# Attention constants hoisted to kernel-lifetime SBUF and set in the preparation block; two normalisation buffers moved into unused node columns

A Trainium2 kernel in raw Bass, reviewed for correctness before it was run.

## The reference

~~~python
import numpy as np
import jax
import jax.numpy as jnp
def _softmax(x, axis=-1):
    return jax.nn.softmax(x, axis=axis)
def _gelu(x):
    return jax.nn.gelu(x, approximate=True)
def _silu(x):
    return jax.nn.silu(x)
def _sigmoid(x):
    return jax.nn.sigmoid(x)
def _layernorm(x, axis=-1, eps=1e-05):
    m = jnp.mean(x, axis=axis, keepdims=True)
    v = jnp.var(x, axis=axis, keepdims=True)
    return (x - m) / jnp.sqrt(v + eps)
def _scatter_add(tgt, idx, src, axis=0):
    return tgt.at[idx].add(src)
def _segment_sum(src, seg, n):
    return jax.ops.segment_sum(src, seg, n)
kernel_name = 'mk_sandwich_d1_jaxref_r8_cef3d3'
def setup_inputs(seed: int=0):
    np.random.seed(seed)
    _w = jnp.asarray
    def _L0_attn_setup():
        import jax, jax.numpy as jnp
        import numpy as np
        B, L, D = (4, 1024, 128)
        KD = 1024
        key = jax.random.key(seed)
        k1, k2, k3 = jax.random.split(key, 3)
        u = jax.random.normal(k1, (B, L, D), dtype=jnp.float32)
        k = jax.random.normal(k2, (D, KD), dtype=jnp.float32)
        skip = jax.random.normal(k3, (D,), dtype=jnp.float32)
        return {'u': u, 'k': k, 'skip': skip}
    _L0_attn_in = _L0_attn_setup()
    def _L0_ffn_setup():
        import jax, jax.numpy as jnp
        import numpy as np
        NUM_NOD = 6
        MAX_PREV = 5
        NUM_EDGE = 20
        D = 128
        H = 8
        LN_EPS = 1e-06
        def _layernorm(x, g, b):
            mu = jnp.mean(x, axis=-1, keepdims=True)
            var = jnp.mean(jnp.square(x - mu), axis=-1, keepdims=True)
            return (x - mu) * jax.lax.rsqrt(var + LN_EPS) * g + b
        def _mha(q, k, v, wq, wk, wv, wo):
            B, S, d = q.shape
            dh = d // H
            qh = (q @ wq).reshape(B, S, H, dh)
            kh = (k @ wk).reshape(B, S, H, dh)
            vh = (v @ wv).reshape(B, S, H, dh)
            scores = jnp.einsum('bqhd,bkhd->bhqk', qh, kh) / jnp.sqrt(jnp.asarray(dh, q.dtype))
            attn = jax.nn.softmax(scores, axis=-1)
            ctx = jnp.einsum('bhqk,bkhd->bqhd', attn, vh).reshape(B, S, d)
            return ctx @ wo
        key = jax.random.key(seed)
        ks = jax.random.split(key, 12)
        B, S = (8, 128)
        scale = 1.0 / np.sqrt(D)
        return {'inputs': jax.random.normal(ks[0], (B, S, D), jnp.float32), 'ew': jax.random.uniform(ks[1], (NUM_NOD, 3), jnp.float32), 'act_w': jax.random.uniform(ks[2], (NUM_NOD,), jnp.float32), 'We': jax.random.normal(ks[3], (NUM_EDGE, D, D), jnp.float32) * scale, 'be': jnp.zeros((NUM_EDGE, D), jnp.float32), 'Wq': jax.random.normal(ks[4], (NUM_NOD, D, D), jnp.float32) * scale, 'Wk': jax.random.normal(ks[5], (NUM_NOD, D, D), jnp.float32) * scale, 'Wv': jax.random.normal(ks[6], (NUM_NOD, D, D), jnp.float32) * scale, 'Wo': jax.random.normal(ks[7], (NUM_NOD, D, D), jnp.float32) * scale, 'ln_g': jnp.ones((D,), jnp.float32), 'ln_b': jnp.zeros((D,), jnp.float32)}
    _L0_ffn_in = _L0_ffn_setup()
    _d = {'L0_attn_u': _L0_attn_in['u'], 'L0_attn_k': _L0_attn_in['k'], 'L0_attn_skip': _L0_attn_in['skip'], 'L0_ffn_ew': _L0_ffn_in['ew'], 'L0_ffn_act_w': _L0_ffn_in['act_w'], 'L0_ffn_We': _L0_ffn_in['We'], 'L0_ffn_be': _L0_ffn_in['be'], 'L0_ffn_Wq': _L0_ffn_in['Wq'], 'L0_ffn_Wk': _L0_ffn_in['Wk'], 'L0_ffn_Wv': _L0_ffn_in['Wv'], 'L0_ffn_Wo': _L0_ffn_in['Wo'], 'L0_ffn_ln_g': _L0_ffn_in['ln_g'], 'L0_ffn_ln_b': _L0_ffn_in['ln_b']}
    _x0 = _d['L0_attn_u']
    _d['L0_attn_u'] = jax.random.normal(jax.random.fold_in(jax.random.key(seed), 1), (16, 256, 128), dtype=_x0.dtype)
    del _x0
    return _d
def reference(L0_attn_u, L0_attn_k, L0_attn_skip, L0_ffn_ew, L0_ffn_act_w, L0_ffn_We, L0_ffn_be, L0_ffn_Wq, L0_ffn_Wk, L0_ffn_Wv, L0_ffn_Wo, L0_ffn_ln_g, L0_ffn_ln_b):
    def _L0_attn_ref(u, k, skip):
        import jax, jax.numpy as jnp
        import numpy as np
        B, L, D = (4, 1024, 128)
        KD = 1024
        u_t = jnp.transpose(u, (0, 2, 1))
        L_ = u_t.shape[-1]
        n = 2 * L_
        u_f = jnp.fft.rfft(u_t, n=n)
        v_f = jnp.fft.rfft(k[:, :L_], n=n)
        y = jnp.fft.irfft(u_f * v_f[None], n=n)[..., :L_]
        y = y + u_t * skip[None, :, None]
        return jnp.transpose(y, (0, 2, 1))
    def _L0_ffn_ref(inputs, ew, act_w, We, be, Wq, Wk, Wv, Wo, ln_g, ln_b):
        import jax, jax.numpy as jnp
        import numpy as np
        NUM_NOD = 6
        MAX_PREV = 5
        NUM_EDGE = 20
        D = 128
        H = 8
        LN_EPS = 1e-06
        def _layernorm(x, g, b):
            mu = jnp.mean(x, axis=-1, keepdims=True)
            var = jnp.mean(jnp.square(x - mu), axis=-1, keepdims=True)
            return (x - mu) * jax.lax.rsqrt(var + LN_EPS) * g + b
        def _mha(q, k, v, wq, wk, wv, wo):
            B, S, d = q.shape
            dh = d // H
            qh = (q @ wq).reshape(B, S, H, dh)
            kh = (k @ wk).reshape(B, S, H, dh)
            vh = (v @ wv).reshape(B, S, H, dh)
            scores = jnp.einsum('bqhd,bkhd->bhqk', qh, kh) / jnp.sqrt(jnp.asarray(dh, q.dtype))
            attn = jax.nn.softmax(scores, axis=-1)
            ctx = jnp.einsum('bhqk,bkhd->bqhd', attn, vh).reshape(B, S, d)
            return ctx @ wo
        nodes = {-1: inputs}
        lind = 0
        for c in range(NUM_NOD):
            nsrc = min(c + 1, MAX_PREV)
            snode = c - nsrc
            eq, ek, ev = (lind + nsrc - 1, lind, lind + nsrc // 2)
            in_q, in_k, in_v = (c - 1, snode, snode + nsrc // 2)
            q = ew[c, 0] * (nodes[in_q] @ We[eq] + be[eq])
            k = ew[c, 1] * (nodes[in_k] @ We[ek] + be[ek])
            v = ew[c, 2] * (nodes[in_v] @ We[ev] + be[ev])
            o = _mha(q, k, v, Wq[c], Wk[c], Wv[c], Wo[c])
            nodes[c] = act_w[c] * o + q
            lind += nsrc
        out = nodes[NUM_NOD - 1]
        return _layernorm(out, ln_g, ln_b)
    x = L0_attn_u
    x = x + _layernorm(_L0_attn_ref(_layernorm(x, axis=-1), L0_attn_k, L0_attn_skip), axis=-1)
    x = x + _layernorm(_L0_ffn_ref(_layernorm(x, axis=-1), L0_ffn_ew, L0_ffn_act_w, L0_ffn_We, L0_ffn_be, L0_ffn_Wq, L0_ffn_Wk, L0_ffn_Wv, L0_ffn_Wo, L0_ffn_ln_g, L0_ffn_ln_b), axis=-1)
    return x
_drawn_inputs = setup_inputs
def setup_inputs(seed=0):
    import zlib
    import numpy as np
    out = dict(_drawn_inputs(seed))
    spreads = {'L0_ffn_be': (0.0, 0.1), 'L0_ffn_ln_g': (1.0, 0.2), 'L0_ffn_ln_b': (0.0, 0.1)}
    factors = {'L0_ffn_Wq': 197.984, 'L0_ffn_Wk': 192.94}
    for name, (base, spread) in spreads.items():
        noise = np.random.default_rng([zlib.crc32(name.encode()), seed]).standard_normal(out[name].shape)
        drawn = base * np.exp(spread * noise) if base else spread * noise
        out[name] = jnp.asarray(drawn.astype(out[name].dtype))
    for name, factor in factors.items():
        out[name] = (out[name] * factor).astype(out[name].dtype)
    return out
~~~

## The kernel before

This version passed the check below.

Parts that the change does not touch are left out, as marked.

~~~python
import numpy as np
import concourse.bass as bass
from concourse import mybir
from contextlib import ExitStack
F32 = mybir.dt.float32
BF16 = mybir.dt.bfloat16
ALU = mybir.AluOpType
ACT = mybir.ActivationFunctionType
AX = mybir.AxisListType
P = 128
D = 128
BATCH, SEQ = 16, 256
TILES = SEQ // P
HEADS, DH = 8, 16
NODES, MAX_PREV = 6, 5
GROUP = 4
GROUPS = BATCH // GROUP
GT = GROUP * TILES
DFT = 2 * P
UNITS = NODES * BATCH
PAIRS = 7
STACK = PAIRS * DH
SHIFT = 3
HALF = HEADS // 2
def edges():
    lind, out = 0, []
    for c in range(NODES):
        nsrc = min(c + 1, MAX_PREV)
        first = c - nsrc
        out.append(((c - 1, first, first + nsrc // 2), (lind + nsrc - 1, lind, lind + nsrc // 2)))
        lind += nsrc
    return out
EDGES = edges()
PLACE = {-1: 0, 0: 1, 1: 2, 2: 3, 3: 4, 4: 4, 5: 0}
PLACES = 5
def transforms():
    n = np.arange(DFT)[:, None]
    f = np.arange(P)[None, :]
    re = np.cos(2 * np.pi * n * f / DFT)
    im = -np.sin(2 * np.pi * n * f / DFT)
    im[:, 0] = 0.0
    nyquist = (-1.0) ** n[:, 0]
    im_n, re_n = im.copy(), re.copy()
# ... lines 44 to 50 left out
MATS = 10
# ... lines 52 to 63 left out
def build(nc, u, k, skip, ew, act_w, We, be, Wq, Wk, Wv, Wo, ln_g, ln_b, dft, out):
    ctx = ExitStack()
    with ctx:
        def sb(name, shape, dt=F32):
            return ctx.enter_context(nc.sbuf_tensor(name, shape, dt))
        def sem(name):
            return ctx.enter_context(nc.semaphore(name))
        node = sb("node", [P, PLACES, BATCH * SEQ])
        x1 = sb("x1", [P, GROUPS, GT * D])
        w_q = sb("w_q", [P, NODES, D])
        w_qh = sb("w_qh", [P, NODES, D])
        w_kh = sb("w_kh", [P, NODES, D])
        w_v = sb("w_v", [P, NODES, D])
        w_o = sb("w_o", [P, NODES, D])
        b_q = sb("b_q", [P, NODES])
        b_k = sb("b_k", [P, NODES])
        b_v = sb("b_v", [P, NODES, D])
        ident = sb("ident", [P, P])
        ident16 = sb("ident16", [P, P], BF16)
        gain = sb("gain", [P, D])
        offset = sb("offset", [P, D])
        scratch = nc.dram_tensor("parts_scratch", (2, 2, 3, DH, HEADS, SEQ), BF16, kind="Internal").ap()
        prepare(nc, locals())
        attend(nc, locals())
        finish(nc, locals())
class Norms:
    def __init__(self, nc, c, name, tiles, eps):
        sb = lambda n, s: c.enter_context(nc.sbuf_tensor(f"{name}_{n}", s, F32))
        sem = lambda n: c.enter_context(nc.semaphore(f"{name}_{n}"))
        self.nc, self.tiles, self.eps = nc, tiles, eps
        self.stats, self.mv = sb("stats", [P, 2, tiles, 6]), sb("mv", [P, 2, tiles, 2])
        self.var, self.root, self.inv, self.t, self.bias = (sb(n, [P, 2, tiles]) for n in ("var", "root", "inv", "t", "bias"))
        self.step = sem("step")
        self.var_ready = sem("var_ready")
        self.root_ready = sem("root_ready")
        self.inv_ready = sem("inv_ready")
        self.applied = sem("applied")
        self.steps = 0
    def link(self, dve, ins):
        self.steps += 1
# ... lines 104 to 126 left out
    link(nc.vector.tensor_scalar(t, t, -0.5, 1.5, ALU.mult, ALU.add))
    link(nc.vector.tensor_tensor(inv, inv, t, ALU.mult))
    nc.vector.scalar_tensor_tensor(out=norm.bias[:, s], in0=norm.mv[:, s, :, 0], scalar=-1.0, in1=inv,
                                   op0=ALU.mult, op1=ALU.mult).then_inc(norm.inv_ready, 1)
def apply_norm(norm, act, g, out, tile):
    act.wait_ge(norm.inv_ready, g + 1)
    s = g % 2
    for i in range(norm.tiles):
        norm.nc.scalar.activation(out(i), tile(i), ACT.Identity, scale=norm.inv[:, s, i:i + 1],
                                  bias=norm.bias[:, s, i:i + 1]).then_inc(norm.applied, 1)
def prepare(nc, v):
    k, skip, ew, act_w, We, be = v["k"], v["skip"], v["ew"], v["act_w"], v["We"], v["be"]
    w_q, w_qh, w_kh, w_v, w_o, b_q, b_k, b_v = (v[n] for n in ("w_q", "w_qh", "w_kh", "w_v", "w_o", "b_q", "b_k", "b_v"))
    ident, ident16, x1, node = v["ident"], v["ident16"], v["x1"], v["node"]
    FOLDS = 2 * NODES
    EDGE_COUNT = sum(min(c + 1, MAX_PREV) for c in range(NODES))
    CHUNK = FOLDS // GROUPS
    ROUNDS = GROUPS + 3
    with ExitStack() as c:
        sb = lambda n, s, dt=F32: c.enter_context(nc.sbuf_tensor(n, s, dt))
        sem = lambda n: c.enter_context(nc.semaphore(n))
        we_kv = sb("we_kv", [P, FOLDS, D])
        w_kv = sb("w_kv", [P, FOLDS, D])
        w_q_in = sb("w_q_in", [P, NODES, D])
        w_k_in = sb("w_k_in", [P, NODES, D])
        we_t = sb("we_t", [P, CHUNK, D])
        be_rows = sb("be_rows", [EDGE_COUNT, D])
        be_t = sb("be_t", [P, EDGE_COUNT])
        b_kv = sb("b_kv", [P, FOLDS])
        b_rep = sb("b_rep", [P, NODES, P])
        ones = sb("ones", [P, P])
        ew_b = sb("ew_b", [P, NODES * 3])
        act_b = sb("act_b", [P, NODES])
        mats = sb("mats", [P, MATS, P])
        coef = sb("coef", [P, 6, D])
        k_in = sb("k_in", [P, SEQ])
        skip_in = sb("skip_in", [P, 1])
        k_t = sb("k_t", [P, TILES, D])
        un = sb("un", [P, 2, GT, D])
        uf = sb("uf", [P, 2, 4, GROUP * D])
        ny = sb("ny", [P, 2, GT, D])
        n1 = sb("n1", [P, 2, GT, D])
        prod = [node[:, 1 + 2 * i:3 + 2 * i, :].rearrange("p a f -> p (a f)")[:, 0:12 * GROUP * D].rearrange(
            "p (n f) -> p n f", n=12) for i in range(2)]
        bank = [c.enter_context(nc.psum_tensor(f"bank{i}", [P, 512], F32)) for i in range(8)]
        turn_bank, y_bank, fold_in, fold_out = bank[0:2], bank[2:6], bank[6], bank[7]
        n_x, n_y, n_1 = Norms(nc, c, "nx", GT, 1e-5), Norms(nc, c, "ny_", GT, 1e-5), Norms(nc, c, "n1_", GT, 1e-5)
        k_loaded, mats_loaded, x_loaded = sem("k_loaded"), sem("mats_loaded"), [sem(f"x_loaded{g}") for g in range(GROUPS)]
        small, loaded = sem("small_loaded"), sem("weights_loaded")
        zeroed, ident_ready, skip_added = sem("zeroed"), sem("ident_ready"), sem("skip_added")
        kt_written, kt_ready, spectra_written, coef_ready = sem("kt_written"), sem("kt_ready"), sem("spectra_written"), sem("coef_ready")
        turn_written, turn_read = sem("turn_written"), sem("turn_read")
        prod_dve, prod_pool, y_written, x1_added = sem("prod_dve"), sem("prod_pool"), sem("y_written"), sem("x1_added")
        wk_turned, be_written, be_ready, bkv_ready, rep_ready = sem("wk_turned"), sem("be_written"), sem("be_ready"), sem("bkv_ready"), sem("rep_ready")
        t_written, t_ready, w_written, w_drained = sem("t_written"), sem("t_ready"), sem("w_written"), sem("w_drained")
        bias_written, bias_ready, done = sem("bias_written"), sem("bias_ready"), sem("done")
        block = c.enter_context(nc.Block())
        xg = v["u"].rearrange("(g b) (t l) d -> g t l b d", b=GROUP, t=TILES)
        tiles = lambda a, s: lambda i: a[:, s, i, :]
        x1g = x1[:, :, :].rearrange("p g (i d) -> p g i d", d=D)
        LOADED, SMALL = 16 * (3 * NODES + 4), 16 * 5
        def by_head(row):
            return row.rearrange("p o (h e) -> p e (o h)", h=HEADS)
        def by_width(row):
            return row.rearrange("p o (e h) -> p e (o h)", h=HEADS)
        def y_tile(g):
            return lambda i: y_bank[2 * (g % 2) + i // GROUP][:, (i % GROUP) * D:(i % GROUP + 1) * D]
        def turn_use(r, i):
            return 4 * min(r, GROUPS) + 2 * max(r - 3, 0) + i
        TERMS = [(0, 0, INV_R), (1, 1, NEG_R), (0, 1, INV_I), (1, 2, INV_I),
                 (0, 3, INV_R), (1, 4, NEG_R), (0, 4, INV_I), (1, 5, INV_I),
                 (2, 0, INV_R), (3, 1, NEG_R), (2, 1, INV_I), (3, 2, INV_I)]
        ON_POOL = (1, 3, 5, 7, 9, 11)
        @block.sync
        def _(sp):
            sp.dma_start(k_in[:, :], k[:, 0:SEQ]).then_inc(k_loaded, 16)
            sp.dma_start(skip_in[:, :], skip.rearrange("(d o) -> d o", o=1)).then_inc(k_loaded, 16)
            for g in range(GROUPS):
                for t in range(TILES):
                    sp.dma_start(x1g[:, g, t * GROUP:(t + 1) * GROUP, :], xg[g, t]).then_inc(x_loaded[g], 16)
                if g == 0:
                    sp.dma_start(mats[:, :, :], v["dft"]).then_inc(mats_loaded, 16)
# ... lines 209 to 222 left out
        def products(eng, engine, g, mine, signal):
            eng.wait_ge(turn_read, turn_use(g, 4))
            if g >= 2:
                eng.wait_ge(y_written, 2 * (g - 1))
            of = lambda ap: ap.rearrange("p (b d) -> p b d", d=D)
            for n in mine:
                a, b, _ = TERMS[n]
                engine.tensor_tensor(of(prod[g % 2][:, n]), of(uf[:, g % 2, a]),
                                     coef[:, b:b + 1, :].to_broadcast([P, GROUP, D]), ALU.mult).then_inc(signal, 1)
        @block.gpsimd
        def _(pool):
            nc.gpsimd.memset(ident[:, :], 0.0).then_inc(zeroed, 1)
            nc.gpsimd.memset(ones[:, :], 1.0).then_inc(zeroed, 1)
            pool.wait_ge(zeroed, 2)
            nc.gpsimd.affine_select(out=ident[:, :], in_=ident[:, :], compare_op=ALU.not_equal, fill=1.0, base=0,
                                    pattern=[[-1, P]], channel_multiplier=1).then_inc(ident_ready, 1)
            pool.wait_ge(ident_ready, 1)
            nc.gpsimd.tensor_copy(ident16[:, :], ident[:, :]).then_inc(done, 1)
            pool.wait_ge(coef_ready, 2)
            for g in range(GROUPS):
                products(pool, nc.gpsimd, g, ON_POOL, prod_pool)
        def turn_weights(dve):
            dve.wait_ge(loaded, LOADED)
            for n in range(NODES):
                nc.vector.tensor_copy(by_width(w_kv[:, 2 * n:2 * n + 1, :]), by_head(w_k_in[:, n:n + 1, :])).then_inc(wk_turned, 1)
            for n in range(NODES):
                nc.vector.tensor_scalar(by_width(w_qh[:, n:n + 1, :]), by_head(w_q_in[:, n:n + 1, :]), float(DH) ** -0.5, None,
                                        ALU.mult).then_inc(done, 1)
        def scale_biases(dve):
            dve.wait_ge(be_written, 1)
            nc.vector.tensor_copy(be_t[:, :], fold_out[:, 0:EDGE_COUNT]).then_inc(be_ready, 1)
            dve.wait_ge(be_ready, 1)
            dve.wait_ge(small, SMALL)
            for n in range(NODES):
                _, (eq, ek, ev) = EDGES[n]
                nc.vector.tensor_tensor(b_q[:, n:n + 1], be_t[:, eq:eq + 1], ew_b[:, 3 * n:3 * n + 1], ALU.mult).then_inc(done, 1)
                for j, e in enumerate((ek, ev)):
# ... lines 260 to 269 left out
        def _(dve):
# ... lines 271 to 285 left out
            for r in range(1, ROUNDS - 1):
# ... lines 287 to 303 left out
                if r >= 2:
                    g = r - 2
                    dve.wait_ge(n_y.applied, GT * (g + 1))
                    nc.vector.tensor_tensor(x1g[:, g], x1g[:, g], ny[:, g % 2], ALU.add).then_inc(x1_added, 1)
                    dve.wait_ge(x1_added, g + 1)
                    row_variances(n_1, dve, g, tiles(x1g, g))
# ... lines 310 to 315 left out
        def _(act):
# ... lines 317 to 331 left out
            for r in range(ROUNDS):
# ... lines 333 to 353 left out
                if r >= 3:
                    for i in range(2):
                        use = turn_use(r, (4 if r < GROUPS else 0) + i)
                        act.wait_ge(turn_written, use + 1)
                        at = GT * P * (r - 3) + 512 * i
                        nc.scalar.copy(node[:, PLACE[-1], at:at + 512], turn_bank[use % 2][:, :]).then_inc(turn_read, 1)
                if 2 <= r < 2 + GROUPS:
                    row_roots(n_1, act, r - 2)
# ... lines 362 to 369 left out
        def _(pe):
# ... lines 371 to 383 left out
            for r in range(ROUNDS):
# ... lines 385 to 393 left out
                if 2 <= r < 2 + GROUPS:
                    g = r - 2
                    if g >= 2:
                        pe.wait_ge(n_y.applied, GT * (g - 1))
                    for t, (first, end) in enumerate(((0, 4), (4, 12))):
                        pool_share = len([n for n in ON_POOL if n < end])
                        pe.wait_ge(prod_pool, len(ON_POOL) * g + pool_share)
                        pe.wait_ge(prod_dve, (len(TERMS) - len(ON_POOL)) * g + end - pool_share)
                        for n in range(first, end):
                            last = nc.tensor.matmul(y_bank[2 * (g % 2) + t][:, :], mats[:, TERMS[n][2], :], prod[g % 2][:, n],
                                                    start=(n == first), stop=(n == end - 1))
                        last.then_inc(y_written, 1)
                if r < GROUPS:
                    for i in range(4):
                        t, m, use = i // 2, (RE0, IN0)[i % 2], turn_use(r, i)
                        pe.wait_ge(n_x.applied, GT * r + GROUP * (t + 1))
                        if use >= 2:
                            pe.wait_ge(turn_read, use - 1)
                        nc.tensor.matmul(turn_bank[use % 2][:, :], mats[:, m, :],
                                         un[:, r % 2, GROUP * t:GROUP * (t + 1)].rearrange("p b d -> p (b d)"),
                                         start=True, stop=True).then_inc(turn_written, 1)
                if r == 1:
                    pe.wait_ge(small, SMALL)
                    nc.tensor.transpose(fold_out[:, 0:EDGE_COUNT], be_rows[:, :], ident[0:EDGE_COUNT, 0:EDGE_COUNT]).then_inc(be_written, 1)
                if r >= 3:
                    g = r - 3
                    pe.wait_ge(n_1.applied, GT * (g + 1))
                    for i in range(2):
                        use = turn_use(r, (4 if r < GROUPS else 0) + i)
                        pe.wait_ge(turn_read, use - 1)
                        for b in range(2):
                            for t in range(TILES):
                                col = (b * TILES + t) * P
                                last = nc.tensor.transpose(turn_bank[use % 2][:, col:col + P],
                                                           n1[:, g % 2, t * GROUP + 2 * i + b, :], ident[:, :])
                        last.then_inc(turn_written, 1)
                if folds:
# ... lines 431 to 437 left out
                        last = nc.tensor.matmul(fold_out[:, (i % CHUNK) * D:(i % CHUNK + 1) * D], we_t[:, i % CHUNK, :], w_kv[:, i, :],
                                                start=True, stop=True)
                    last.then_inc(w_written, 1)
                if r == ROUNDS - 2:
                    pe.wait_ge(bkv_ready, FOLDS)
                    pe.wait_ge(rep_ready, NODES)
                    for n in range(4):
                        last = nc.tensor.matmul(fold_in[:, n * D:(n + 1) * D], b_rep[:, n, :], w_kv[:, 2 * n + 1, :], start=True, stop=True)
                    last.then_inc(bias_written, 1)
                    pe.wait_ge(w_drained, FOLDS)
                    for n in range(NODES):
                        nc.tensor.matmul(fold_out[:, 2 * D + n:2 * D + n + 1], w_kv[:, 2 * n, :], b_kv[:, 2 * n:2 * n + 1], start=True, stop=True)
                    for n in range(4, NODES):
                        last = nc.tensor.matmul(fold_out[:, (n - 4) * D:(n - 3) * D], b_rep[:, n, :], w_kv[:, 2 * n + 1, :], start=True, stop=True)
                    last.then_inc(bias_written, 1)
def attend(nc, v):
    node, ident, ident16 = v["node"], v["ident"], v["ident16"]
    w_q, w_qh, w_kh, w_v, w_o, b_q, b_k, b_v = (v[n] for n in ("w_q", "w_qh", "w_kh", "w_v", "w_o", "b_q", "b_k", "b_v"))
    scratch = v["scratch"]
    SLOTS = 4
    DELAY = 2
    ONES_FROM = STACK // 32 * 32
    with ExitStack() as c:
        sb = lambda n, s, dt=F32: c.enter_context(nc.sbuf_tensor(n, s, dt))
        ps = lambda n, s, dt=F32: c.enter_context(nc.psum_tensor(n, s, dt))
        sem = lambda n: c.enter_context(nc.semaphore(n))
        qs = [sb(f"qs{i}", [STACK + SHIFT, HEADS, SEQ], BF16) for i in range(SLOTS)]
        ks = [sb(f"ks{i}", [STACK + SHIFT, HEADS, SEQ], BF16) for i in range(SLOTS)]
        parts = [sb(n, [P, 3, SEQ], BF16) for n in ("q_parts", "k_parts")]
        rest = [sb(n, [P, SEQ]) for n in ("q_rest", "k_rest")]
        v_src = [sb(f"v_src{i}", [P, SEQ]) for i in range(2)]
        values = [sb(f"values{i}", [P, TILES, HEADS, 2 * DH]) for i in range(SLOTS)]
        probs = sb("probs", [P, HEADS, TILES * SEQ])
        neg_max = sb("neg_max", [P, 2, HALF * TILES])
        max_rest = sb("max_rest", [P, 2, HALF * TILES])
        max_parts = sb("max_parts", [P, 2, SHIFT, HALF * TILES], BF16)
        max_rows = [sb(f"max_rows{i}", [SHIFT * HALF * TILES, P], BF16) for i in range(2)]
        ctx_t = sb("ctx_t", [P, 2, SEQ])
        zeros = sb("zeros", [P, SEQ])
        recip = sb("recip", [P, TILES * HEADS])
        ctx_n = sb("ctx_n", [P, TILES, HEADS, DH])
        ctx_nt = sb("ctx_nt", [P, SEQ])
        bank_a = [ps(f"bank_a{i}", [P, 512]) for i in range(2)]
        bank_b = [ps(f"bank_b{i}", [P, 512]) for i in range(2)]
        bank_c = ps("bank_c", [P, 512])
        bank_j = [ps(f"bank_j{i}", [P, 512]) for i in range(3)]
        JOBS = {"q": 0, "k": 0, "m1": 3, "qh": 0, "v": 0, "t1": 4, "m0": 2, "t2": 4, "o": 4}
        ORDER = list(JOBS)
        written = {j: sem(f"{j}_written") for j in JOBS}
        drained = {j: sem(f"{j}_drained") for j in JOBS}
        a_written, a_drained, b_written, exp_done = sem("a_written"), sem("a_drained"), sem("b_written"), sem("exp_done")
        pv_done, ctx_drained = sem("pv_done"), sem("ctx_drained")
        hi_ready = {"qh": sem("q_hi_ready"), "k": sem("k_hi_ready")}
        mid_ready = {"qh": sem("q_mid_ready"), "k": sem("k_mid_ready")}
        lo_ready = {"qh": sem("q_lo_ready"), "k": sem("k_lo_ready")}
        saved = {"qh": sem("q_saved"), "k": sem("k_saved")}
        stacked = {j: [sem(f"{j}_stacked{i}") for i in range(2)] for j in ("qh", "k")}
        max_step, max_ready = sem("max_step"), [sem(f"max_ready{i}") for i in range(2)]
        max_stacked = [sem(f"max_stacked{i}") for i in range(2)]
        src_ready, recip_ready, ones_ready = sem("src_ready"), sem("recip_ready"), sem("ones_ready")
        zeros_ready = sem("zeros_ready")
        SLOT = {"k": 1, "qh": 0}
        TENSOR = {"qh": 0, "k": 1}
        def bank_free(eng, job, s):
            at = ORDER.index(job)
            for back in range(3, 1000, 3):
                steps, other = 0, at - back
                while other < 0:
                    other, steps = other + len(ORDER), steps + 1
                unit = s.back(steps + JOBS[ORDER[other]])
                if unit.exists and not (unit.reg is None and unit.base >= UNITS):
                    eng.wait_ge(drained[ORDER[other]], unit.count(1, 1))
                    return
                if s.base - steps < 0 and s.reg is None:
                    return
        def columns(c_, unit):
            b = Step(unit.base - BATCH * c_, unit.reg)
            return b.count(SEQ)
        def at(place, c_, unit):
            start = columns(c_, unit)
            if isinstance(start, int):
                return node[:, place, start:start + SEQ]
            return node[:, place, bass.ds(start, SEQ)]
        def pe_projection(pe, job, s, c_):
            u = s
# ... lines 523 to 529 left out
            elif job == "k":
                ins = nc.tensor.matmul(b[:, 0:SEQ], w_kh[:, c_, :], at(PLACE[k_from], c_, u), start=True, stop=True)
            elif job == "qh":
                pe.wait_ge(drained["q"], u.count(1, 1))
                ins = nc.tensor.matmul(b[:, 0:SEQ], w_qh[:, c_, :], at(PLACE[c_], c_, u), start=True, stop=True)
            else:
                pe.wait_ge(src_ready, u.count(1, 1))
                for t in range(TILES):
                    ins = nc.tensor.matmul(b[:, t * D:(t + 1) * D], v_src[u.base % 2][:, t * P:(t + 1) * P], w_v[:, c_, :],
                                           start=True, stop=True)
            ins.then_inc(written[job], 1)
        def pe_scores(pe, u, h):
            q_, k_ = qs[u.base % SLOTS], ks[u.base % SLOTS]
            if h == 0:
                pe.wait_ge(stacked["qh"][u.base % 2], u.count(32, 32, per=2))
                pe.wait_ge(stacked["k"][u.base % 2], u.count(48, 48, per=2))
            n = u.count(8, h - 1)
            if u.reg is not None or u.base * 8 + h >= 2:
                pe.wait_ge(a_drained, n)
            for t in range(TILES):
                ins = nc.tensor.matmul(bank_a[h % 2][:, t * SEQ:(t + 1) * SEQ], q_[0:STACK, h, t * P:(t + 1) * P],
                                       k_[0:STACK, h, :], start=True, stop=True)
            ins.then_inc(a_written, 1)
        def pe_shifted(pe, u, h):
            q_, k_ = qs[u.base % SLOTS], ks[u.base % SLOTS]
            if h % HALF == 0:
                pe.wait_ge(max_stacked[h // HALF], u.count(16, 16))
# ... lines 557 to 562 left out
        def pe_values(pe, u, half):
# ... lines 564 to 567 left out
            for t in range(TILES):
                for j in range(HALF):
                    h = HALF * half + j
                    ins = nc.tensor.matmul(bank_c[32 * j:32 * j + 32, half * SEQ:(half + 1) * SEQ],
                                           values[u.base % SLOTS][:, t, h, :], probs[:, h, t * SEQ:(t + 1) * SEQ],
                                           start=(t == 0), stop=(t == TILES - 1), skip_group_check=True)
            ins.then_inc(pv_done, 1)
        def pe_shift_rows(pe, s, half):
# ... lines 576 to 578 left out
            pe.wait_ge(max_ready[half], u.count(1, 1))
            n = SHIFT * HALF * TILES
            nc.tensor.transpose(bank_j[ORDER.index(job) % 3].bitcast(BF16)[0:n, 0:P],
                                max_parts[:, half].rearrange("p s m -> p (s m)"), ident16[:, :]).then_inc(written[job], 1)
# ... lines 583 to 711 left out
        def dve_step(dve, s, cs):
            p, a, b, e = s, s.back(2), s.back(3), s.back(4)
            for h in range(HEADS):
# ... lines 715 to 718 left out
                if h == 4 and e.exists:
                    dve.wait_ge(written["t1"], e.count(1, 1))
                    t1 = bank_j[ORDER.index("t1") % 3][:, :].rearrange("p (m w) -> p m w", w=2 * DH)
                    nc.vector.reciprocal(recip[:, :].rearrange("p (m o) -> p m o", o=1), t1[:, :, DH:DH + 1]).then_inc(recip_ready, 1)
                    dve.wait_ge(recip_ready, e.count(1, 1))
                    if s.reg is not None or e.base >= 1:
                        dve.wait_ge(written["t2"], e.count(1))
# ... lines 726 to 730 left out
                if h == 3 and p.exists:
                    dve.wait_ge(written["v"], p.count(1, 1))
                    if s.reg is not None or p.base >= SLOTS:
                        dve.wait_ge(pv_done, p.count(2, -2 * SLOTS + 2))
                    src = bank_j[ORDER.index("v") % 3][:, 0:SEQ].rearrange("p (t h e) -> p t h e", t=TILES, h=HEADS)
                    bias = b_v[:, cs[0]:cs[0] + 1, :].rearrange("p o (h e) -> p o h e", h=HEADS)
# ... lines 737 to 739 left out
                if h == 7 and e.exists:
                    dve.wait_ge(written["o"], e.count(1, 1))
                    dst = at(PLACE[cs[4]], cs[4], e)
                    nc.vector.tensor_tensor(dst, bank_j[ORDER.index("o") % 3][:, 0:SEQ], dst, ALU.add).then_inc(drained["o"], 1)
        def pool_split(pool, job, u):
            t = TENSOR[job]
            pool.wait_ge(drained[job], u.count(1, 1))
            nc.gpsimd.tensor_tensor(parts[t][:, 1, :], rest[t][:, :], zeros[:, :], ALU.add).then_inc(mid_ready[job], 1)
            pool.wait_ge(mid_ready[job], u.count(1, 1))
            nc.gpsimd.tensor_tensor(parts[t][:, 2, :], rest[t][:, :], parts[t][:, 1, :], ALU.subtract).then_inc(lo_ready[job], 1)
        def pool_split_max(pool, u, half):
            pool.wait_ge(a_drained, u.count(8, HALF * (half + 1)))
            if u.reg is not None or u.base >= 1:
                pool.wait_ge(written[f"m{half}"], u.count(1))
            m = max_parts[:, half]
            n = 6 * half
            nc.gpsimd.tensor_tensor(m[:, 0], neg_max[:, half], zeros[:, 0:HALF * TILES], ALU.add).then_inc(max_step, 1)
            pool.wait_ge(max_step, u.count(6, 3 * half + 1))
            nc.gpsimd.tensor_tensor(max_rest[:, half], neg_max[:, half], m[:, 0], ALU.subtract).then_inc(max_step, 1)
            pool.wait_ge(max_step, u.count(6, 3 * half + 2))
            nc.gpsimd.tensor_tensor(m[:, 1], max_rest[:, half], zeros[:, 0:HALF * TILES], ALU.add).then_inc(max_step, 1)
            pool.wait_ge(max_step, u.count(6, 3 * half + 3))
            nc.gpsimd.tensor_tensor(m[:, 2], max_rest[:, half], m[:, 1], ALU.subtract).then_inc(max_ready[half], 1)
        def pool_step(pool, s, cs):
            p, a = s, s.back(2)
            if p.exists:
                c_ = cs[0]
                v_from = EDGES[c_][0][2]
                if v_from >= 0:
                    pool.wait_ge(drained["o"], p.back(BATCH * (c_ - v_from)).count(1, 1))
                if s.reg is not None or p.base >= 2:
                    pool.wait_ge(written["v"], p.count(1, -1))
                nc.gpsimd.tensor_tensor(v_src[p.base % 2][:, :], at(PLACE[v_from], c_, p), zeros[:, :], ALU.add).then_inc(src_ready, 1)
                pool_split(pool, "k", p)
            if a.exists:
                pool_split_max(pool, a, 0)
            if p.exists:
                pool_split(pool, "qh", p)
            if a.exists:
                pool_split_max(pool, a, 1)
        def sp_save(sp, job, u):
            t = TENSOR[job]
            sp.wait_ge(lo_ready[job], u.count(1, 1))
            dst = scratch[u.base % 2, t]
            sp.dma_start(dst.rearrange("s e h q -> (e h) s q"), parts[t][:, :, :]).then_inc(saved[job], 16)
        def sp_stack(sp, job, u):
            t = TENSOR[job]
            src = scratch[u.base % 2, t].rearrange("s e h q -> s e (h q)")
            dst = (qs, ks)[t][u.base % SLOTS]
            sp.wait_ge(saved[job], u.count(16, 16))
            if job == "qh":
                chunks = [(2, src.rearrange("s e f -> (s e) f")), (1, src[0:1])]
            else:
                chunks = [(3, src[0:1]), (3, src[1:2]), (1, src[2:3])]
            row = 0
            for times, part in chunks:
                rows = times * (DH if job == "k" or times == 1 else 3 * DH)
                if job == "qh" and times == 2:
                    part = part.rearrange("(o r) f -> o r f", o=1)
                part = part.to_broadcast([times, part.shape[1], HEADS * SEQ])
                sp.dma_start(dst[row:row + rows, :, :].rearrange("r h q -> r (h q)"), part).then_inc(stacked[job][u.base % 2], 16)
                row += rows
        def send_shift_rows(eng, u, half):
            eng.wait_ge(drained[f"m{half}"], u.count(1, 1))
            dst = qs[u.base % SLOTS][STACK:STACK + SHIFT, HALF * half:HALF * (half + 1), :]
            eng.dma_start(dst.rearrange("s h (t q) -> s (h t) q", t=TILES), max_rows[half][:, :]).then_inc(max_stacked[half], 16)
        def sp_step(sp, s, cs):
            p = s
            if p.exists:
                sp_save(sp, "k", p)
                sp_stack(sp, "k", p)
                sp_save(sp, "qh", p)
                sp_stack(sp, "qh", p)
        def run(eng, step):
            for c_ in range(NODES + 1):
                first = 8 if c_ == 0 else 4
                for j in range(first if c_ < NODES else 4):
                    s = Step(BATCH * c_ + j)
                    step(eng, s, [min(max(s.base - lag, 0) // BATCH, NODES - 1) for lag in range(5)])
                if c_ < NODES:
                    with eng.Fori(0, (BATCH - first) // 4) as it:
                        for j in range(4):
                            step(eng, Step(BATCH * c_ + first + j, it), [c_] * 5)
        block = c.enter_context(nc.Block())
        @block.gpsimd
        def _(pool):
            pool.wait_ge(zeros_ready, 1)
            run(pool, pool_step)
        @block.scalar
        def _(act):
            run(act, act_step)
        @block.vector
        def _(dve):
            for i in range(SLOTS):
                nc.vector.memset(values[i][:, :, :, DH:2 * DH], 1.0)
                nc.vector.memset(ks[i][ONES_FROM:STACK + SHIFT, :, :], 1.0).then_inc(ones_ready, 1)
            nc.vector.memset(zeros[:, :], 0.0).then_inc(zeros_ready, 1)
            run(dve, dve_step)
        @block.tensor
        def _(pe):
            pe.wait_ge(ones_ready, SLOTS)
            run(pe, pe_step)
        @block.sync
        def _(sp):
            sp.wait_ge(ones_ready, SLOTS)
            run(sp, sp_step)
def finish(nc, v):
    node, ident, x1, gain, offset = v["node"], v["ident"], v["x1"], v["gain"], v["offset"]
    with ExitStack() as c:
        sb = lambda n, s: c.enter_context(nc.sbuf_tensor(n, s, F32))
        sem = lambda n: c.enter_context(nc.semaphore(n))
        z = sb("z", [P, 2, GT, D])
        o = sb("o", [P, 2, GT, D])
        bank = [c.enter_context(nc.psum_tensor(f"fbank{i}", [P, 512], F32)) for i in range(4)]
        n_a, n_b = Norms(nc, c, "na", GT, 1e-6), Norms(nc, c, "nb", GT, 1e-5)
        turned, gained, offset_added = sem("turned"), sem("gained"), sem("offset_added")
        o_ready, stored = sem("o_ready"), [sem(f"stored{g}") for g in range(GROUPS)]
        og = v["out"].rearrange("(g b) (t l) d -> g t l b d", b=GROUP, t=TILES)
        x1g = x1[:, :, :].rearrange("p g (i d) -> p g i d", d=D)
        last_node = node[:, PLACE[NODES - 1], :].rearrange("p (g b t l) -> p g b t l", g=GROUPS, b=GROUP, t=TILES)
        spread = lambda a: a[:, :].rearrange("p (o d) -> p o d", o=1).to_broadcast([P, GT, D])
        tiles = lambda a, s: lambda i: a[:, s, i, :]
        def turned_tile(g):
            return lambda i: bank[2 * (g % 2) + i // GROUP][:, (i % GROUP) * D:(i % GROUP + 1) * D]
        block = c.enter_context(nc.Block())
        @block.tensor
        def _(pe):
            for g in range(GROUPS):
                if g >= 2:
                    pe.wait_ge(n_a.applied, GT * (g - 1))
                for i in range(GT):
                    last = nc.tensor.transpose(turned_tile(g)(i), last_node[:, g, i % GROUP, i // GROUP, :], ident[:, :])
                last.then_inc(turned, 1)
        @block.scalar
        def _(act):
            for g in range(GROUPS + 1):
                if g < GROUPS:
                    row_roots(n_a, act, g)
                    if g >= 2:
                        act.wait_ge(n_b.applied, GT * (g - 1))
                    apply_norm(n_a, act, g, tiles(z, g % 2), turned_tile(g))
                if g >= 1:
# ... lines 882 to 885 left out
                    apply_norm(n_b, act, b, tiles(o, b % 2), tiles(z, b % 2))
        @block.gpsimd
        def _(pool):
            for g in range(GROUPS):
                pool.wait_ge(gained, g + 1)
                nc.gpsimd.tensor_tensor(z[:, g % 2], z[:, g % 2], spread(offset), ALU.add).then_inc(offset_added, 1)
        @block.vector
        def _(dve):
            for g in range(GROUPS + 2):
# ... lines 895 to 905 left out
                if g < GROUPS:
                    dve.wait_ge(n_a.applied, GT * (g + 1))
                    nc.vector.tensor_tensor(z[:, g % 2], z[:, g % 2], spread(gain), ALU.mult).then_inc(gained, 1)
                if 1 <= g <= GROUPS:
                    b = g - 1
                    dve.wait_ge(n_b.applied, GT * (b + 1))
                    nc.vector.tensor_tensor(o[:, b % 2], o[:, b % 2], x1g[:, b], ALU.add).then_inc(o_ready, 1)
        @block.sync
        def _(sp):
            for g in range(GROUPS):
                sp.wait_ge(o_ready, g + 1)
                for t in range(TILES):
                    sp.dma_start(og[g, t], o[:, g % 2, t * GROUP:(t + 1) * GROUP, :]).then_inc(stored[g], 16)
            for g in range(GROUPS):
                sp.wait_ge(stored[g], 16 * TILES)
_INS = ["L0_attn_u", "L0_attn_k", "L0_attn_skip", "L0_ffn_ew", "L0_ffn_act_w", "L0_ffn_We", "L0_ffn_be",
        "L0_ffn_Wq", "L0_ffn_Wk", "L0_ffn_Wv", "L0_ffn_Wo", "L0_ffn_ln_g", "L0_ffn_ln_b"]
def kernel(**inputs):
# ... lines 924 to 927 left out
    for name in _INS:
        a = np.ascontiguousarray(inputs[name])
        arrays[f"in_{name}"] = a
        args.append(nc.dram_tensor(f"in_{name}", a.shape, mybir.dt.from_np(a.dtype), kind="ExternalInput").ap())
    arrays["in_dft"] = transforms()
    args.append(nc.dram_tensor("in_dft", arrays["in_dft"].shape, F32, kind="ExternalInput").ap())
    args.append(nc.dram_tensor("out_0", (BATCH, SEQ, D), F32, kind="ExternalOutput").ap())
# ... lines 935 to 938 left out
~~~

## The change

The tiles that hold constants for the attention phase (`ks` with its rows of ones, `values` with its columns of ones, and `zeros`) are now allocated for the whole kernel. GpSimd fills them during preparation, where it would otherwise wait for the spectra. The attention phase then starts with no memsets on VectorE and no start-up semaphores. To pay for the longer lifetimes, the preparation buffers `ny` and `n1` move into the tails of the node places that `prod` already borrows.

~~~diff
--- before.py
+++ after.py
@@ -21,8 +21,9 @@
 PAIRS = 7
 STACK = PAIRS * DH
 SHIFT = 3
 HALF = HEADS // 2
+SLOTS = 4
 def edges():
     lind, out = 0, []
     for c in range(NODES):
         nsrc = min(c + 1, MAX_PREV)
@@ -81,8 +82,11 @@
         ident = sb("ident", [P, P])
         ident16 = sb("ident16", [P, P], BF16)
         gain = sb("gain", [P, D])
         offset = sb("offset", [P, D])
+        ks = [sb(f"ks{i}", [STACK + SHIFT, HEADS, SEQ], BF16) for i in range(SLOTS)]
+        values = [sb(f"values{i}", [P, TILES, HEADS, 2 * DH]) for i in range(SLOTS)]
+        zeros = sb("zeros", [P, SEQ])
         scratch = nc.dram_tensor("parts_scratch", (2, 2, 3, DH, HEADS, SEQ), BF16, kind="Internal").ap()
         prepare(nc, locals())
         attend(nc, locals())
         finish(nc, locals())
@@ -141,8 +145,9 @@
     FOLDS = 2 * NODES
     EDGE_COUNT = sum(min(c + 1, MAX_PREV) for c in range(NODES))
     CHUNK = FOLDS // GROUPS
     ROUNDS = GROUPS + 3
+    ONES_FROM = STACK // 32 * 32
     with ExitStack() as c:
         sb = lambda n, s, dt=F32: c.enter_context(nc.sbuf_tensor(n, s, dt))
         sem = lambda n: c.enter_context(nc.semaphore(n))
         we_kv = sb("we_kv", [P, FOLDS, D])
@@ -163,12 +168,11 @@
         skip_in = sb("skip_in", [P, 1])
         k_t = sb("k_t", [P, TILES, D])
         un = sb("un", [P, 2, GT, D])
         uf = sb("uf", [P, 2, 4, GROUP * D])
-        ny = sb("ny", [P, 2, GT, D])
-        n1 = sb("n1", [P, 2, GT, D])
-        prod = [node[:, 1 + 2 * i:3 + 2 * i, :].rearrange("p a f -> p (a f)")[:, 0:12 * GROUP * D].rearrange(
-            "p (n f) -> p n f", n=12) for i in range(2)]
+        later = [node[:, 1 + 2 * i:3 + 2 * i, :].rearrange("p a f -> p (a f)") for i in range(2)]
+        prod = [a[:, 0:12 * GROUP * D].rearrange("p (n f) -> p n f", n=12) for a in later]
+        ny, n1 = [a[:, 12 * GROUP * D:12 * GROUP * D + 2 * GT * D].rearrange("p (s n d) -> p s n d", s=2, n=GT) for a in later]
         bank = [c.enter_context(nc.psum_tensor(f"bank{i}", [P, 512], F32)) for i in range(8)]
         turn_bank, y_bank, fold_in, fold_out = bank[0:2], bank[2:6], bank[6], bank[7]
         n_x, n_y, n_1 = Norms(nc, c, "nx", GT, 1e-5), Norms(nc, c, "ny_", GT, 1e-5), Norms(nc, c, "n1_", GT, 1e-5)
         k_loaded, mats_loaded, x_loaded = sem("k_loaded"), sem("mats_loaded"), [sem(f"x_loaded{g}") for g in range(GROUPS)]
@@ -237,8 +241,12 @@
             nc.gpsimd.affine_select(out=ident[:, :], in_=ident[:, :], compare_op=ALU.not_equal, fill=1.0, base=0,
                                     pattern=[[-1, P]], channel_multiplier=1).then_inc(ident_ready, 1)
             pool.wait_ge(ident_ready, 1)
             nc.gpsimd.tensor_copy(ident16[:, :], ident[:, :]).then_inc(done, 1)
+            nc.gpsimd.memset(v["zeros"][:, :], 0.0)
+            for i in range(SLOTS):
+                nc.gpsimd.memset(v["values"][i][:, :, :, DH:2 * DH], 1.0)
+                nc.gpsimd.memset(v["ks"][i][ONES_FROM:STACK + SHIFT, :, :], 1.0)
             pool.wait_ge(coef_ready, 2)
             for g in range(GROUPS):
                 products(pool, nc.gpsimd, g, ON_POOL, prod_pool)
         def turn_weights(dve):
@@ -452,29 +460,24 @@
                     last.then_inc(bias_written, 1)
 def attend(nc, v):
     node, ident, ident16 = v["node"], v["ident"], v["ident16"]
     w_q, w_qh, w_kh, w_v, w_o, b_q, b_k, b_v = (v[n] for n in ("w_q", "w_qh", "w_kh", "w_v", "w_o", "b_q", "b_k", "b_v"))
-    scratch = v["scratch"]
-    SLOTS = 4
+    scratch, ks, values, zeros = v["scratch"], v["ks"], v["values"], v["zeros"]
     DELAY = 2
-    ONES_FROM = STACK // 32 * 32
     with ExitStack() as c:
         sb = lambda n, s, dt=F32: c.enter_context(nc.sbuf_tensor(n, s, dt))
         ps = lambda n, s, dt=F32: c.enter_context(nc.psum_tensor(n, s, dt))
         sem = lambda n: c.enter_context(nc.semaphore(n))
         qs = [sb(f"qs{i}", [STACK + SHIFT, HEADS, SEQ], BF16) for i in range(SLOTS)]
-        ks = [sb(f"ks{i}", [STACK + SHIFT, HEADS, SEQ], BF16) for i in range(SLOTS)]
         parts = [sb(n, [P, 3, SEQ], BF16) for n in ("q_parts", "k_parts")]
         rest = [sb(n, [P, SEQ]) for n in ("q_rest", "k_rest")]
         v_src = [sb(f"v_src{i}", [P, SEQ]) for i in range(2)]
-        values = [sb(f"values{i}", [P, TILES, HEADS, 2 * DH]) for i in range(SLOTS)]
         probs = sb("probs", [P, HEADS, TILES * SEQ])
         neg_max = sb("neg_max", [P, 2, HALF * TILES])
         max_rest = sb("max_rest", [P, 2, HALF * TILES])
         max_parts = sb("max_parts", [P, 2, SHIFT, HALF * TILES], BF16)
         max_rows = [sb(f"max_rows{i}", [SHIFT * HALF * TILES, P], BF16) for i in range(2)]
         ctx_t = sb("ctx_t", [P, 2, SEQ])
-        zeros = sb("zeros", [P, SEQ])
         recip = sb("recip", [P, TILES * HEADS])
         ctx_n = sb("ctx_n", [P, TILES, HEADS, DH])
         ctx_nt = sb("ctx_nt", [P, SEQ])
         bank_a = [ps(f"bank_a{i}", [P, 512]) for i in range(2)]
@@ -493,11 +496,9 @@
         saved = {"qh": sem("q_saved"), "k": sem("k_saved")}
         stacked = {j: [sem(f"{j}_stacked{i}") for i in range(2)] for j in ("qh", "k")}
         max_step, max_ready = sem("max_step"), [sem(f"max_ready{i}") for i in range(2)]
         max_stacked = [sem(f"max_stacked{i}") for i in range(2)]
-        src_ready, recip_ready, ones_ready = sem("src_ready"), sem("recip_ready"), sem("ones_ready")
-        zeros_ready = sem("zeros_ready")
-        SLOT = {"k": 1, "qh": 0}
+        src_ready, recip_ready = sem("src_ready"), sem("recip_ready")
         TENSOR = {"qh": 0, "k": 1}
         def bank_free(eng, job, s):
             at = ORDER.index(job)
             for back in range(3, 1000, 3):
@@ -822,27 +823,20 @@
                             step(eng, Step(BATCH * c_ + first + j, it), [c_] * 5)
         block = c.enter_context(nc.Block())
         @block.gpsimd
         def _(pool):
-            pool.wait_ge(zeros_ready, 1)
             run(pool, pool_step)
         @block.scalar
         def _(act):
             run(act, act_step)
         @block.vector
         def _(dve):
-            for i in range(SLOTS):
-                nc.vector.memset(values[i][:, :, :, DH:2 * DH], 1.0)
-                nc.vector.memset(ks[i][ONES_FROM:STACK + SHIFT, :, :], 1.0).then_inc(ones_ready, 1)
-            nc.vector.memset(zeros[:, :], 0.0).then_inc(zeros_ready, 1)
             run(dve, dve_step)
         @block.tensor
         def _(pe):
-            pe.wait_ge(ones_ready, SLOTS)
             run(pe, pe_step)
         @block.sync
         def _(sp):
-            sp.wait_ge(ones_ready, SLOTS)
             run(sp, sp_step)
 def finish(nc, v):
     node, ident, x1, gain, offset = v["node"], v["ident"], v["x1"], v["gain"], v["offset"]
     with ExitStack() as c:
~~~

## The check

The check is the build for the chip, then a run in the instruction-level simulator with its race detector on. The run must end, and the outputs must be finite and agree with the reference within bounds. The ways it can end:

A. it passes
B. a data race: two accesses to the same memory (SBUF, PSUM or DRAM) that nothing orders, a PSUM bank conflict among them
C. a semaphore race: a wait that different increments can meet, or an increment or clear that is not ordered with a wait and can change what the wait sees
D. deadlock or hang: instructions wait on each other for ever, whether the build finds the cycle, the simulator stops, or the run times out
E. NaN or inf turns up in an output or on the way
F. wrong values: finite, but they differ from the reference by more than the check allows
G. a read of memory that was never written or still holds another tile's data, or an access out of bounds
H. the build refuses the kernel: no space, an operand or instruction that the hardware rules do not allow, or a check of the builder such as low-precision accumulation
I. the chip stops the program with an error

## The review, before the run

**SBUF space (per partition).** The kernel-lifetime tensors were 118,576 B: `node` 81,920, `x1` 16,384, six weight-sized tensors 18,432, and small ones. The change adds `ks` 4 × 4,096, `values` 4 × 2,048 and `zeros` 1,024, giving 144,176 B.

Preparation's own tensors were about 77,988 B, norms included, and lose 16,384 B with `ny` and `n1`. The peak is about 205,780 B, or 201 KiB. The Trainium skill's SBUF page gives about 208 KiB usable on trn2, so it fits with roughly 7 KiB spare. Without the aliasing the peak would be 217 KiB, which explains the move. Attention keeps its old total, and the final phase stays smaller. A 192 KiB allocator limit would refuse this, but the page assigns that figure to trn1.

**Aliasing `ny` and `n1` on `node`.** Each `later[i]` covers two places, 2 × 4,096 = 8,192 elements. `prod` takes `0:6144`, and the new buffer takes `6144:8192`, exactly 2·GT·D = 2,048. The four regions are disjoint.

The visible write to `node` in preparation is the ScalarE copy into `PLACE[-1]`, which is place 0, while the borrowed places are 1 to 4. `ny` and `n1` are now access patterns instead of tensors. The visible uses, `ny[:, g % 2]`, `a[:, s, i, :]` and `n1[:, g % 2, t * GROUP + 2 * i + b, :]`, index them with the same four dimensions. Their double-buffering and waits (`n_y.applied`, `x1_added`, `n_1.applied`) are unchanged.

**Attention overwriting those places.** The q results go to place 1 and onward only after preparation's block ends. The block end must join all engines with their work finished. In `finish`, TensorE transposes `last_node` with no wait, although VectorE writes the last `"o"` results at the end of `attend`. The passing version already relied on this.

**New memsets without `then_inc`.** This is the place that deserves the least trust. GpSimd writes `zeros`, `values` and `ks`, and later GpSimd, TensorE and the SP DMAs use them.
- Later GpSimd products in the same block increment `prod_pool`, 6 × 4 = 24 times. TensorE's last wait is `6*3 + 6 = 24`, so TensorE cannot reach the block end before the products finish, and the earlier memsets with them.
- The skill's GPSIMD page warns that consecutive Pool instructions are not a barrier between cores. Here a semaphore chain and the block boundary separate each write from its first read.
- Before the change, VectorE's `values` memset also had no increment and was covered by the following `ks` memset's increment. That reliance on a later increment passed.

**`ks` rows 96–114.** `ONES_FROM = 112 // 32 * 32 = 96`, as before. The stacking DMAs rewrite rows 0–111 (48 + 48 + 16), leaving ones in rows 112–114. SP first waits for `lo_ready`, which GpSimd raises in attention after the block boundary, so the DMA follows the memset. No preparation tensor shares these bytes, so nothing overwrites the constants before use.

**Removed waits.** `ones_ready` and `zeros_ready` also made TensorE, SP and GpSimd follow VectorE's entry into attention. That could have hidden an unordered reuse of PSUM banks 6 and 7 (`fold_in`, `fold_out` becoming `bank_j`). The block join covers it, as the `finish` argument shows. No visible wait is left without an increment.

**Names.** `SLOTS` is now a module global. `SLOT` and the local `ONES_FROM` have no remaining visible use in `attend`. A use in omitted lines would stop the build.

**Instruction legality.** The memsets are SBUF-only, start at partition 0 or 96, and keep the patterns VectorE used. GpSimd touches no PSUM here.

**Deadlock.** The memsets sit before `pool.wait_ge(coef_ready, 2)` and wait on nothing. They only add GpSimd time.

**Numerics.** The constants have the same values and dtypes, and all visible arithmetic is unchanged.

Chances: A 86%, B 5%, C 1%, D 1%, E 1%, F 1%, G 1%, H 4%, I 0%.

Forecast: A.

## The result

The version failed with a data race.

~~~text
RaceCondition: Serialization hazard (Pool instruction with Q7 core 6 writing SBUF partitions 96-111 then Pool instruction with Q7 core 0 writing SBUF partitions 96-111): the earlier instruction is Pool instruction #11 and engine Pool is only synchronized with Pool instructions through #8 when the current instruction issues; two Q7 cores both reading, or both writing, the same 16 SBUF partitions at the same time can corrupt data and hang the Pool engine (seen on trn2 hardware). Make the Pool engine wait for the earlier instruction's completion before it issues the current one.
Earlier instruction:
I-101 :  PL Memset out=[dt.float32@values0_set+16:[[512, 128], [32, 16], [1, 16]]] mode=Const constant=1065353216 
Current instruction:
I-102 :  PL Memset out=[dt.bfloat16@ks0_set+196608:[[2048, 19], [1, 2048]]] mode=Const constant=16256 
~~~

## The repair

A later version passed the same check. Against the failing version:

~~~diff
--- before.py
+++ after.py
@@ -171,19 +171,19 @@
         uf = sb("uf", [P, 2, 4, GROUP * D])
         later = [node[:, 1 + 2 * i:3 + 2 * i, :].rearrange("p a f -> p (a f)") for i in range(2)]
         prod = [a[:, 0:12 * GROUP * D].rearrange("p (n f) -> p n f", n=12) for a in later]
         ny, n1 = [a[:, 12 * GROUP * D:12 * GROUP * D + 2 * GT * D].rearrange("p (s n d) -> p s n d", s=2, n=GT) for a in later]
         bank = [c.enter_context(nc.psum_tensor(f"bank{i}", [P, 512], F32)) for i in range(8)]
         turn_bank, y_bank, fold_in, fold_out = bank[0:2], bank[2:6], bank[6], bank[7]
         n_x, n_y, n_1 = Norms(nc, c, "nx", GT, 1e-5), Norms(nc, c, "ny_", GT, 1e-5), Norms(nc, c, "n1_", GT, 1e-5)
         k_loaded, mats_loaded, x_loaded = sem("k_loaded"), sem("mats_loaded"), [sem(f"x_loaded{g}") for g in range(GROUPS)]
         small, loaded = sem("small_loaded"), sem("weights_loaded")
-        zeroed, ident_ready, skip_added = sem("zeroed"), sem("ident_ready"), sem("skip_added")
+        zeroed, filled, ident_ready, skip_added = sem("zeroed"), sem("filled"), sem("ident_ready"), sem("skip_added")
         kt_written, kt_ready, spectra_written, coef_ready = sem("kt_written"), sem("kt_ready"), sem("spectra_written"), sem("coef_ready")
         turn_written, turn_read = sem("turn_written"), sem("turn_read")
         prod_dve, prod_pool, y_written, x1_added = sem("prod_dve"), sem("prod_pool"), sem("y_written"), sem("x1_added")
         wk_turned, be_written, be_ready, bkv_ready, rep_ready = sem("wk_turned"), sem("be_written"), sem("be_ready"), sem("bkv_ready"), sem("rep_ready")
         t_written, t_ready, w_written, w_drained = sem("t_written"), sem("t_ready"), sem("w_written"), sem("w_drained")
         bias_written, bias_ready, done = sem("bias_written"), sem("bias_ready"), sem("done")
         block = c.enter_context(nc.Block())
         xg = v["u"].rearrange("(g b) (t l) d -> g t l b d", b=GROUP, t=TILES)
         tiles = lambda a, s: lambda i: a[:, s, i, :]
@@ -236,22 +236,25 @@
         @block.gpsimd
         def _(pool):
             nc.gpsimd.memset(ident[:, :], 0.0).then_inc(zeroed, 1)
             nc.gpsimd.memset(ones[:, :], 1.0).then_inc(zeroed, 1)
             pool.wait_ge(zeroed, 2)
             nc.gpsimd.affine_select(out=ident[:, :], in_=ident[:, :], compare_op=ALU.not_equal, fill=1.0, base=0,
                                     pattern=[[-1, P]], channel_multiplier=1).then_inc(ident_ready, 1)
             pool.wait_ge(ident_ready, 1)
             nc.gpsimd.tensor_copy(ident16[:, :], ident[:, :]).then_inc(done, 1)
-            nc.gpsimd.memset(v["zeros"][:, :], 0.0)
+            nc.gpsimd.memset(v["zeros"][:, :], 0.0).then_inc(filled, 1)
             for i in range(SLOTS):
-                nc.gpsimd.memset(v["values"][i][:, :, :, DH:2 * DH], 1.0)
-                nc.gpsimd.memset(v["ks"][i][ONES_FROM:STACK + SHIFT, :, :], 1.0)
+                nc.gpsimd.memset(v["values"][i][:, :, :, DH:2 * DH], 1.0).then_inc(filled, 1)
+            pool.wait_ge(filled, 1 + SLOTS)
+            for i in range(SLOTS):
+                nc.gpsimd.memset(v["ks"][i][ONES_FROM:STACK + SHIFT, :, :], 1.0).then_inc(filled, 1)
+            pool.wait_ge(filled, 1 + 2 * SLOTS)
             pool.wait_ge(coef_ready, 2)
             for g in range(GROUPS):
                 products(pool, nc.gpsimd, g, ON_POOL, prod_pool)
         def turn_weights(dve):
             dve.wait_ge(loaded, LOADED)
             for n in range(NODES):
                 nc.vector.tensor_copy(by_width(w_kv[:, 2 * n:2 * n + 1, :]), by_head(w_k_in[:, n:n + 1, :])).then_inc(wk_turned, 1)
             for n in range(NODES):
                 nc.vector.tensor_scalar(by_width(w_qh[:, n:n + 1, :]), by_head(w_q_in[:, n:n + 1, :]), float(DH) ** -0.5, None,
~~~

## Which parts matter

Each of these was run through the same check:

- only the part of the repair at lines 180 to 180 (from `zeroed, ident_ready, skip_added = sem("zeroed"), sem("ident_ready"), s`) of the failing version: failed with a data race, as before

## Why

**The fault.** The change moved the constant fills from VectorE to GpSimd and left them with no increments and no waits:

- `nc.gpsimd.memset(v["values"][i][:, :, :, DH:2 * DH], 1.0)` covers partitions 0 to 127.
- `nc.gpsimd.memset(v["ks"][i][ONES_FROM:STACK + SHIFT, :, :], 1.0)` starts at partition 96 and covers 112 + 3 − 96 = 19 partitions.

GpSimd is eight Q7 cores of 16 partitions each. The message shows that a core's share is counted from the instruction's first partition. In the `values` memset, core 6 writes partitions 96-111. In the `ks` memset, core 0 writes 96-111, and core 1 would take 112-114.

The cores do not wait for each other between instructions. Core 0 can finish its 16 partitions of `values[0]` and start on `ks[0]` while core 6 is still writing `values[0]`. Two cores then write the same 16 partitions at once, which the checker forbids. The two tensors share no bytes, so the clash is over partitions and not over addresses.

**The message in numbers.** The output `ks0_set+196608:[[2048, 19], [1, 2048]]` is row 96 × 2048, 19 partitions. `values0_set+16` is the `DH` column offset. These are the two memsets of the loop's `i = 0` trip.

The last wait in code order before them that covers Pool work is `pool.wait_ge(ident_ready, 1)`, on the `affine_select`. Counting back from the `values[0]` memset as #11, `zeros` is #10, the `ident16` copy is #9 and the `affine_select` is #8. That agrees with "synchronized with Pool instructions through #8".

**Other places of the same kind.** As written, the order of cores on partition 96 and up switches eight times:

- seven times between the `values` and `ks` memsets;
- once from `ks[3]` to the first product, whose output again covers 128 partitions. `pool.wait_ge(coef_ready, 2)` stands between them, but no visible line makes it wait for the memsets.

The check stopped at the first, so the other seven were not reported (not run).

**The repair.** It groups the fills by start partition and puts a completion wait at each remaining switch:

- The `zeros` and `values` memsets all cover 128 partitions, so each core keeps the same partitions. `pool.wait_ge(filled, 1 + SLOTS)` needs 1 + 4 = 5 increments, so all five are complete before any `ks` memset issues. Each core takes instructions in order, so the earlier `ident16` copy is also done.
- The four `ks` memsets all start at 96, so they need no wait between them.
- `pool.wait_ge(filled, 1 + 2 * SLOTS)` needs 9, and separates the `ks` fills from the products.

This cures the fault. A Pool instruction completes only when all eight cores are done, so the waits do keep two cores off the same partitions.

The partial run added only the declaration of `filled` and failed as before, which is expected since it orders nothing. The working part lies in the rest, which is the increments, the regrouping and the two waits.

The `ny` and `n1` aliasing, the longer lifetimes of `ks`, `values` and `zeros`, and the removed `ones_ready` and `zeros_ready` have nothing to do with it. They remain in the version that passed.

**Not settled.** No run leaves out only the second wait or only the regrouping. That the second wait is needed follows from the visible code and the core assignment (not run).

## On a chip

Yes by the tool message, which says that two Q7 cores writing the same 16 partitions at once can corrupt data and hang the Pool engine, and that this was seen on trn2 hardware. The Trainium skill's GPSIMD Engine Reference supports the mechanism, since it says that nothing but an instruction's own implementation holds one core back while another finishes the previous instruction. It does not itself describe the write-against-write case, and no chip run of this kernel is shown.

## The review in hindsight

The review pointed at the right lines, "New memsets without `then_inc`", and cited the right warning. It then closed the doubt with: "Here a semaphore chain and the block boundary separate each write from its first read." That checked each fill against its later readers. It did not check each fill against the next Pool instruction in the same loop.

A second step passed over the deciding fact: "The memsets are SBUF-only, start at partition 0 or 96, and keep the patterns VectorE used." The sentence is right about legality, but it stops there and draws nothing from the two start partitions. On GpSimd the start partition decides which core serves which partitions.

The code showed the warning sign before any run: a 128-partition memset, then a 19-partition memset from 96, then a 128-partition memset again, with no wait between. The same block waits after its earlier memsets with `pool.wait_ge(zeroed, 2)`.

In fairness, the pages speak only of reads of another core's writes, and describe core k as owning partitions 16k to 16k+15. That a core's share follows the start partition, and that two writes also clash, is shown by the tool message and not spelled out on the pages. The reading should have left B well above 5%, though not certain.

The space count, the alias arithmetic and the handling of the removed waits are consistent with the repaired version, which kept all of them and passed.

## What to carry to other kernels

When work moves from VectorE to GpSimd, list the Pool instructions in order with the first partition and partition count of each one's inputs and output. Where two of them, neighbours or not, have no completion wait or explicit drain between them, and both read, or both write, a common partition through operands that start at different partitions, different Q7 cores may touch the same 16 partitions, so the later one needs a wait that covers the earlier one's completion, or an explicit drain, even if the tensors share no bytes. Group instructions that start at the same partition to keep the number of such waits small. Ordering each write before its readers is not enough.
